# A change to a kernel

A Trainium2 kernel in Tile. Each change is traced through the code before it is run; then its result is given, and at the end why.

## The inputs

The reference program's inputs, by name, type and shape:

~~~text
L0_attn_a_x: float32 [2, 2048, 256]
L0_attn_a_gamma: float32 [256]
L0_attn_a_w_qkva: float32 [768, 256]
L0_attn_b_W_q: float32 [256, 1024]
L0_attn_b_W_k: float32 [256, 1024]
L0_attn_b_W_v: float32 [256, 1024]
L0_attn_b_W_o: float32 [1024, 256]
L0_ffn_W1: float32 [1024, 256]
L0_ffn_b1: float32 [1024]
L0_ffn_W2: float32 [256, 1024]
L0_ffn_b2: float32 [256]
~~~

## The kernel

This version passes the check below. Parts that the changes do not touch are left out, as marked.

~~~python
from contextlib import ExitStack
import concourse.bass as bass
import concourse.tile as tile
from concourse import mybir
from concourse.masks import make_identity, make_upper_triangular
from concourse._compat import with_exitstack
FP = mybir.dt.float32
AF = mybir.ActivationFunctionType
ALU = mybir.AluOpType
AX = mybir.AxisListType
P = 128
B, T, D = 2, 2048, 256
ND = D // P
FF = 4 * D
NF = FF // P
H, DK = 16, 64
NPR = H * DK // P
NCH = B * T // P
CPB = T // P
BC = 4
BT = BC * P
NBLK = T // BT
CH = 64
SQ = 32
NQ = P // SQ
HF, HB, HD, HK = NF // 2, BT // 2, D // 2, H * DK // 2
# ... lines 27 to 29 left out
def kernel_body(
    ctx: ExitStack,
    tc: tile.TileContext,
    x: bass.AP,
    gamma: bass.AP,
    wqkva_t: bass.AP,
    w_q: bass.AP,
    w_k: bass.AP,
    w_v: bass.AP,
    w_o: bass.AP,
    w1_t: bass.AP,
    b1: bass.AP,
    w2_t: bass.AP,
    b2: bass.AP,
    out: bass.AP,
):
    nc = tc.nc
    xf = x.rearrange("b t d -> (b t) d")
    of = out.rearrange("b t d -> (b t) d")
    const = ctx.enter_context(tc.tile_pool(name="const", bufs=1))
    psum_pool = ctx.enter_context(tc.tile_pool(name="psum", bufs=1, space=bass.MemoryType.PSUM))
    rings = {"ps": list(range(8))}
    def bank(shape, name, tag="ps"):
        ring = rings[tag]
        ring.append(ring.pop(0))
        return psum_pool.tile(shape, FP, tag=f"bank{ring[-1]}", bufs=1, name=name)
    def three_rings():
        order = rings["ps"]
        rings.update(ps=order[:4], uT=order[4:6], oT=order[6:])
# ... lines 59 to 83 stand in the diff
    for c in range(BC):
        g = blocks[0] + c
        (nc.scalar if c % 2 else nc.sync).dma_start(out=x_sb[:, g, :], in_=xf[g * P : (g + 1) * P, :])
    nc.scalar.dma_start(out=gam, in_=gamma)
    for part in (2, 1, 0):
        cols = slice(part * D, (part + 1) * D)
        nc.sync.dma_start(out=wqkva[:, :, cols], in_=wqkva_t[:, cols].rearrange("(c p) e -> p c e", p=P))
    nc.sync.dma_start(out=x_sb[:, blocks[1] : blocks[1] + BC, :], in_=rows(xf, blocks[1], BC))
    for c in range(ND):
        nc.sync.dma_start(out=w1[:, c, :], in_=w1_t[c * P : (c + 1) * P, :])
    nc.sync.dma_start(out=x_sb[:, blocks[2] : blocks[2] + BC, :], in_=rows(xf, blocks[2], BC))
    nc.sync.dma_start(out=w2, in_=w2_t.rearrange("(c p) e -> p c e", p=P))
    for g0 in blocks[3:]:
        nc.sync.dma_start(out=x_sb[:, g0 : g0 + BC, :], in_=rows(xf, g0, BC))
    for w_sb, w_in in ((wk, w_k), (wq, w_q), (wv, w_v), (wo, w_o)):
        nc.sync.dma_start(out=w_sb, in_=w_in.rearrange("(c p) e -> p c e", p=P))
    make_identity(nc, ident)
    mask = early.tile([P, P], FP, name="mask")
# ... lines 102 to 106 left out
    for c in range(2):
        r = slice(c * CH, (c + 1) * CH)
        nc.gpsimd.tensor_copy(mask2[r, :], mask[r, r])
    ones = early.tile([P, P], FP, name="ones")
# ... lines 111 to 114 left out
    def chunks(g0, n=BC):
        return list(range(g0, g0 + n))
    def norm_stats(pool, cs, rms=False, bias=False, between=None):
        n, g0 = len(cs), cs[0]
# ... lines 119 to 128 left out
        if rms:
            nc.vector.tensor_scalar(r, var, LN_EPS, RMS_EPS * RMS_EPS / D, ALU.add, ALU.mult)
# ... lines 131 to 140 left out
    def norm_rows(pool, cs, stats, xn=None, **kw):
        mv, rs, nb = stats
        if xn is None:
            xn = pool.tile([P, len(cs), D], FP, tag="xn", name=f"xn{cs[0]}", **kw)
        for c, g in enumerate(cs):
            if nb is None:
                nc.vector.tensor_scalar(
                    xn[:, c, :], x_sb[:, g, :], mv[:, c, 0:1], rs[:, c : c + 1],
                    ALU.subtract, ALU.mult,
# ... lines 150 to 156 left out
    def norm_turned(pool, cs, xn, rms=False, xnT=None, **kw):
        n, g0 = len(cs), cs[0]
        if xnT is None:
            xnT = pool.tile([P, ND, n * P], FP, tag="xnT", name=f"xnT{g0}", **kw)
# ... lines 161 to 182 left out
    def ternary_sum(pool, w, name, on_vector):
# ... lines 184 to 191 left out
        for k in range(n):
            size = pool.tile([P, D], FP, tag="abs", name=f"abs_{name}{k}")
            nc.scalar.activation(size, wf[:, k * D : (k + 1) * D], AF.Abs, accum_out=part[:, k : k + 1])
        return part
    def ternary_total(pool, part, name):
        tot = pool.tile([P, 1], FP, tag="tot", name=f"tot_{name}")
        nc.vector.tensor_reduce(tot, part, AX.X, ALU.add)
        return tot
    def ternary_scale(pool, w, tot, name):
        n = w.shape[1] * w.shape[2]
        pm = bank([P, 1], f"pm_{name}")
        nc.tensor.matmul(pm, lhsT=ones, rhs=tot, start=True, stop=True)
        hs = pool.tile([P, 1], FP, tag="hs", name=f"hs_{name}")
        nc.vector.tensor_scalar(hs, pm, 1.0 / (P * n), 1e-8, ALU.mult, ALU.max)
# ... lines 206 to 209 left out
    def ternary_part(pool, w, scale, part, name):
        hs, nhs = scale
        n = w.shape[1] * w.shape[2] // 4
        wf = w.rearrange("p c e -> p (c e)")[:, part * n : (part + 1) * n]
        t = pool.tile([P, n], FP, tag="t", name=f"t_{name}{part}")
        nc.vector.scalar_tensor_tensor(t, wf, hs, wf, ALU.is_gt, ALU.subtract)
        nc.vector.scalar_tensor_tensor(t, wf, nhs, t, ALU.is_lt, ALU.subtract)
        nc.gpsimd.tensor_tensor(wf, wf, t, ALU.subtract)
    def scan_part(pool, g0, n, xnT, e, last, between=None):
        nt = n * P
        ps = []
        for part in (2, 1, 0):
            pq = bank([P, BT], f"pq{g0}_{e}_{part}")
            col = part * D + e * P
            for d in range(ND):
                nc.tensor.matmul(
                    pq[:, :nt], lhsT=wqkva[:, d, col : col + P], rhs=xnT[:, d, :],
                    start=(d == 0), stop=(d == ND - 1),
# ... lines 228 to 232 left out
        a = pool.tile([P, BT], FP, tag="a", name=f"a{g0}_{e}")
        nc.scalar.activation(a[:, :nt], pa, AF.Sigmoid)
        sc = pool.tile([P, BT], FP, tag="sc", name=f"sc{g0}_{e}")
        nc.vector.tensor_tensor_scan(sc[:, :nt], a[:, :nt], pkv, last.get(e, 0.0), ALU.mult, ALU.add)
        end = pool.tile([P, 1], FP, tag="end", bufs=6, name=f"end{g0}_{e}")
        nc.gpsimd.tensor_copy(end, sc[:, nt - 1 : nt])
        last[e] = end
        y = pool.tile([P, BT], FP, tag="y", name=f"y{g0}_{e}")
        nc.vector.tensor_tensor(y[:, :nt], sc[:, :nt], pq, ALU.mult)
        return y
    def scan_add(g0, n, ys):
        for e, y in enumerate(ys):
            py = bank([P, BC, P], f"py{g0}_{e}")
# ... lines 246 to 248 left out
            nc.vector.tensor_tensor(xs, xs, py[:, :n, :], ALU.add)
    def ffn_weights_in():
        lo, hi = slice(0, HF * P), slice(HF * P, FF)
        A11, A12, A21, A22 = w1[:, 0, lo], w1[:, 1, lo], w1[:, 0, hi], w1[:, 1, hi]
        S1, S2, S3, S4 = w1_s[:, 0, :], w1_s[:, 1, :], A21, w1_s[:, 2, :]
        nc.gpsimd.tensor_tensor(S1, A21, A22, ALU.add)
        nc.gpsimd.tensor_tensor(S2, S1, A11, ALU.subtract)
        nc.gpsimd.tensor_tensor(S3, A11, A21, ALU.subtract)
        nc.gpsimd.tensor_tensor(S4, A12, S2, ALU.subtract)
    def ffn_weights_out(first):
        lo, hi = slice(0, HF), slice(HF, NF)
        l, r = slice(0, HD), slice(HD, D)
        B11, B12, B21, B22 = w2[:, lo, l], w2[:, lo, r], w2[:, hi, l], w2[:, hi, r]
        T1, T2, T3, T4 = w2_t3[:, 0], w2_t3[:, 1], B12, w2_t3[:, 2]
        if first:
            nc.gpsimd.tensor_tensor(T1, B12, B11, ALU.subtract)
        else:
# ... lines 266 to 279 stand in the diff
        T1, T2, T3, T4 = t[:, 0, :], t[:, 1, :], B12, t[:, 2, :]
        nc.gpsimd.tensor_tensor(T1, B12, B11, ALU.subtract)
        nc.gpsimd.tensor_tensor(T2, B22, T1, ALU.subtract)
        nc.gpsimd.tensor_tensor(T3, B22, B12, ALU.subtract)
        nc.gpsimd.tensor_tensor(T4, B21, T2, ALU.subtract)
    def ffn_rows(pool, g0, xnT, ts=None):
        if ts is None:
            t = pool.tile([P, 4, HB], FP, tag="xT", bufs=1, name=f"xT{g0}")
            ts = [t[:, i, :] for i in range(4)]
        l, r = slice(0, HB), slice(HB, BT)
        B11, B12, B21, B22 = xnT[:, 0, l], xnT[:, 0, r], xnT[:, 1, l], xnT[:, 1, r]
        T1, T2, T3, T4 = ts
        nc.gpsimd.tensor_tensor(T1, B12, B11, ALU.subtract)
        nc.gpsimd.tensor_tensor(T2, B22, T1, ALU.subtract)
        nc.gpsimd.tensor_tensor(T3, B22, B12, ALU.subtract)
        nc.gpsimd.tensor_tensor(T4, B21, T2, ALU.subtract)
        return xnT, ts
    def ffn_in(g0, rhs, hT, tags=("ps", "ps", "ps"), apart=False):
        xnT, (T1, T2, T3, T4) = rhs
        l, r = slice(0, HB), slice(HB, BT)
        lo, hi = slice(0, HF * P), slice(HF * P, FF)
        A11, A12, S3, A22 = w1[:, 0, lo], w1[:, 1, lo], w1[:, 0, hi], w1[:, 1, hi]
        S1, S2, S4 = w1_s[:, 0, :], w1_s[:, 1, :], w1_s[:, 2, :]
        B11, B21, B22 = xnT[:, 0, l], xnT[:, 1, l], xnT[:, 1, r]
        X, Y, Z = {}, {}, {}
        def product(at, a, name, tag, A, Bm):
            new = a not in at
            if new:
                at[a] = bank([P, 2, HB], f"h{name}{g0}_{a}", tag)
            for j in range(2):
                f = 2 * a + j
                nc.tensor.matmul(
                    at[a][:, j, :], lhsT=A[:, f * P : (f + 1) * P], rhs=Bm,
                    start=(new and j == 0), stop=True, skip_group_check=True,
                )
        def C(i, k, a):
            return hT[a + (2 if i == 2 else 0)][:, :, l if k == 1 else r]
        def gelu(i, k, a, src=None):
            for j in range(2):
                f = 2 * a + j + (HF if i == 2 else 0)
                out = C(i, k, a)[:, j, :]
                nc.scalar.activation(
                    out, out if src is None else src[:, j, :], AF.Gelu, bias=b1_sb[:, f : f + 1]
                )
        def p1(a):
            product(X, a, "x", tags[0], A11, B11)
            nc.scalar.copy(C(1, 1, a), X[a])
            if apart:
                nc.vector.tensor_tensor(C(1, 1, a), C(1, 1, a), Y[a], ALU.add)
        def p2(a):
            product(Y, a, "y", tags[1], A12, B21)
            if apart:
                return
            nc.vector.tensor_tensor(C(1, 1, a), C(1, 1, a), Y[a], ALU.add)
            if a == 1:
                gelu(1, 1, 0)
        def p6(a):
            product(X, a, "x", tags[0], S2, T2)
            nc.scalar.copy(C(1, 2, a), X[a])
            if apart:
                gelu(1, 1, a)
            elif a == 0:
                gelu(1, 1, 1)
        def p5(a):
            product(Z, a, "z", tags[2], S1, T1)
            nc.vector.tensor_copy(C(2, 2, a), Z[a])
        def p7(a):
            product(X, a, "x", tags[0], S3, T3)
            nc.vector.tensor_tensor(C(2, 2, a), C(2, 2, a), X[a], ALU.add)
            gelu(2, 2, a)
        def p3(a):
            product(Z, a, "z", tags[2], S4, B22)
# ... lines 352 to 369 left out
    def ffn_out(sums, g0, hT, store=False, tags=("ps", "ps", "ps")):
        l, r = slice(0, HB), slice(HB, BT)
        A11, A12 = [h[:, :, l] for h in hT[:2]], [h[:, :, l] for h in hT[2:]]
        A21, A22 = [h[:, :, r] for h in hT[:2]], [h[:, :, r] for h in hT[2:]]
        cl, cr = slice(0, HD), slice(HD, D)
        lo, hi = slice(0, HF), slice(HF, NF)
        B11, B21, B22, T3 = w2[:, lo, cl], w2[:, hi, cl], w2[:, hi, cr], w2[:, lo, cr]
        T1, T2, T4 = (w2_t3[:, i] for i in range(3))
        banks = {}
# ... lines 379 to 397 left out
        S1, S2 = room(), room()
# ... lines 399 to 402 left out
        S3, S4 = room(), room()
# ... lines 404 to 430 left out
    def run(steps, n=None):
        for _ in steps if n is None else zip(range(n), steps):
            pass
    def front(scan_pool, ffn_pool, tern_pool, then, later):
        last = [{} for _ in range(B)]
        units = [(blocks[0], 2), (blocks[0] + 2, 2)] + [(g0, BC) for g0 in blocks[1:]]
        st, xn, xnT, ys, fst, fn = {}, {}, {}, {}, {}, {}
# ... lines 438 to 442 left out
        def t_(u):
            xnT[u] = norm_turned(scan_pool, chunks(*units[u]), xn.pop(u), rms=True)
        def q_(u, e, between=None):
            g0, n = units[u]
            ys.setdefault(u, []).append(scan_part(scan_pool, g0, n, xnT[u], e, last[g0 // CPB], between))
        def a_(u):
            scan_add(*units[u], ys.pop(u))
        def fs_(i):
            fst[i] = norm_stats(ffn_pool, chunks(blocks[i]), bias=True)
        def fr_(i):
            fn[i] = norm_rows(ffn_pool, chunks(blocks[i]), fst.pop(i), bufs=1)
        def ft_(i):
            fn[i] = norm_turned(ffn_pool, chunks(blocks[i]), fn[i], bufs=1)
        def fw_(i):
            fn[i] = ffn_rows(ffn_pool, blocks[i], fn[i])
        def tern(w, scale, part):
            ternary_part(tern_pool, w, scale, part, "w1" if w is w1 else "w2")
        scales = {}
        def quarters_1():
            scales[1] = ternary_scale(tern_pool, w1, tot1, "w1")
            tern(w1, scales[1], 0)
            tern(w1, scales[1], 1)
        def quarters_2():
            scales[2] = ternary_scale(tern_pool, w2, tot2, "w2")
            tern(w2, scales[2], 0)
# ... lines 468 to 476 left out
        tot1 = ternary_total(tern_pool, ternary_sum(tern_pool, w1, "w1", True), "w1")
# ... lines 478 to 485 left out
        sum2 = ternary_sum(tern_pool, w2, "w2", False)
        s_(4)
        a_(1)
        tern(w1, scales[1], 2)
# ... lines 490 to 492 left out
        tern(w1, scales[1], 3)
        ffn_weights_in()
        tot2 = ternary_total(tern_pool, sum2, "w2")
# ... lines 496 to 501 left out
        tern(w2, scales[2], 1)
# ... lines 503 to 505 left out
        tern(w2, scales[2], 2)
        ft_(0)
        q_(4, 1)
        fw_(0)
        tern(w2, scales[2], 3)
        for i in range(len(blocks)):
            u = i + 4
            g0 = blocks[i]
# ... lines 514 to 519 stand in the diff
                ffn_weights_out(True)
                ffn_weights_out(False)
            elif i + 1 == len(blocks):
                then[0]()
            def middle():
                run(steps, 3)
                if u < len(units):
                    a_(u)
            def outputs():
                run(steps, 2)
# ... lines 530 to 533 left out
                if i > 0 and u + 1 < len(units):
                    r_(u + 1)
                run(steps, 2)
            def rest():
                nonlocal steps
                middle()
                run(steps)
                steps = ffn_out(hidden_sums(ffn_pool, g0), g0, hT)
# ... lines 542 to 546 left out
            run(steps, 1)
            if i + 1 < len(blocks):
# ... lines 549 to 553 left out
                elif i == 1:
# ... lines 555 to 557 left out
            run(steps, 2)
            if u + 1 < len(units):
                t_(u + 1)
            run(steps)
            if u + 1 < len(units):
                q_(u + 1, 0)
            if i + 2 < len(blocks):
                fs_(i + 2)
            if u + 2 < len(units):
# ... lines 567 to 573 stand in the diff
        steps = [(b, n) for n in range(CPB) for b in range(B)]
        d = [dict() for _ in steps]
        before = {}
        act, dve = nc.scalar.copy, nc.vector.tensor_copy
# ... lines 578 to 617 stand in the diff
            def product(self, at, i, tag=None):
                new = tag is not None
                shape = [P, NPR // 2, P] if self.nm == "qT" else [P, HK]
                if new:
                    setattr(self, at, bank(shape, f"h{self.nm}{self.n}_{at}", tag))
                to = getattr(self, at)
# ... lines 624 to 630 stand in the diff
                    nc.tensor.matmul(
                        to, lhsT=self.A[i], rhs=self.B[i], start=new, stop=True, skip_group_check=True
                    )
            def add(self, c, at):
                nc.vector.tensor_tensor(self.C[c], self.C[c], getattr(self, at), ALU.add)
            def go(self, *which):
                for i in which:
                    if i == 2:
                        self.product("Y", 2, "ps")
                    elif i == 1:
                        self.take()
                        self.product("X", 1, self.tag)
                        act(self.C[11], self.X)
                    elif i == 0:
                        self.add(11, "Y")
                    elif i == 5:
                        self.product("Z", 5, self.tag)
                        act(self.C[22], self.Z)
                    elif i == 6:
                        self.product("X", 6)
                        act(self.C[12], self.X)
                    elif i == 7:
                        self.product("X", 7)
                        self.add(22, "X")
                    elif i == 3:
                        self.product("Z", 3)
                        self.add(12, "Z")
# ... lines 658 to 666 stand in the diff
                    nc.tensor.transpose(pt[:, j, :], src(4 * g + j), ident)
                nc.vector.tensor_copy(t[:, 4 * g : 4 * g + 4, :], pt)
            d[s][nm] = t
        mask8 = mask2.unsqueeze(1).to_broadcast([P, NPR, CH])
        def products(s, left, nm):
            b, n = steps[s]
            banks = [bank([P, NPR, CH], f"h{nm}{b}_{n}_{h}") for h in range(2)]
            for p in range(NPR):
                for c in range(2):
                    for h in range(2):
                        nc.tensor.matmul(
                            banks[h][halves[c], p, :], lhsT=d[s][left][halves[h], p, halves[c]],
                            rhs=d[s]["qT"][halves[h], p, halves[c]], start=True, stop=True,
                        )
            d[s][nm] = pool.tile([P, 2, NPR, CH], FP, tag=nm, bufs=1, name=f"{nm}{b}_{n}")
            for h in range(2):
                nc.vector.tensor_tensor(d[s][nm][:, h], banks[h], mask8, ALU.mult)
        def inter(s, sums, nm):
            b, n = steps[s]
            banks = [bank([P, NPR, CH], f"h{nm}{b}_{n}_{c}", nm) for c in range(2)]
            for p in range(NPR):
                for c in range(2):
                    if d[s][sums][c] is None:
                        continue
                    for h in range(2):
                        nc.tensor.matmul(
                            banks[c][halves[h ^ c], p, :], lhsT=d[s][sums][c][halves[h], p, :],
                            rhs=d[s]["qT"][halves[h], p, halves[c]],
# ... lines 695 to 701 stand in the diff
                for c in range(2):
                    for h in range(2):
                        nc.tensor.matmul(
                            banks[c][halves[h ^ c], p, :], lhsT=d[s][nat][halves[c], feats(h, p)],
                            rhs=d[s][pm][halves[c], h, p, :],
# ... lines 707 to 716 stand in the diff
            prev = before.get((b, sums))
            last = n == CPB - 1
            banks = [bank([P, NPR, DK], f"h{sums}{b}_{n}_{c}") for c in range(1 if last else 2)]
            for p in range(NPR):
                for c in range(len(banks)):
                    for h in range(2):
                        nc.tensor.matmul(
                            banks[c][halves[h], p, :], lhsT=d[s][left][halves[c], feats(h, p)],
                            rhs=d[s][right][halves[c], feats(h, p)], start=True, stop=True,
                        )
            d[s][sums] = [prev]
            for c in range(len(banks)):
                t = state.tile([P, NPR, DK], FP, tag=f"{sums}{b}", bufs=3, name=f"{sums}{b}_{n}_{c}")
                if prev is None:
                    nc.vector.tensor_copy(t, banks[c])
                else:
                    nc.vector.tensor_tensor(t, prev, banks[c], ALU.add)
                d[s][sums].append(t)
                prev = t
            before[b, sums] = prev
        def outward(s, half):
            b, n = steps[s]
            if half == 0:
                d[s]["y"] = bank([P, D], f"hy{b}_{n}")
            py = d[s]["y"]
            for p in range(half * NPR // 2, (half + 1) * NPR // 2):
                nc.tensor.matmul(
                    py, lhsT=d[s]["oT"][:, p, :], rhs=wo[:, p, :],
                    start=(p == 0), stop=(p == NPR - 1),
                )
            if half == 1:
# ... lines 748 to 779 stand in the diff
        stats = norm_stats(norm_pool, pair(1), bias=True)
        k, q = Seven(0, "kN", "uT"), Seven(0, "qT", "oT")
        k.go(2, 1)
        q.go(2, 1)
        k.go(0, 5, 6)
        q.go(0, 5, 6)
# ... lines 786 to 792 stand in the diff
        v = Seven(0, "vN", "oT")
        v.go(2, 1)
        v.go(0, 5, 6)
# ... lines 796 to 802 stand in the diff
            inter(s, "S", "uT")
            products(s, "kT", "p1")
            if first and n + 2 < CPB:
                stats = norm_stats(norm_pool, pair(n + 2), bias=True)
            elif s == NS - 4:
                last.stats()
            elif s == NS - 2:
                last.second_stats()
            if s == 0:
                v.go(4)
                pairs[1] = norm_turned(norm_pool, pair(1), xn, bufs=1)
                pair_sums(1)
            if s % 2 == 1 and more:
                q, v = Seven(n + 1, "qT", "uT"), Seven(n + 1, "vN", "oT")
# ... lines 817 to 851 stand in the diff
                last.rows()
            elif s == NS - 1:
# ... lines 854 to 891 stand in the diff
    pairs = {}
    def pair(n):
        return [b * CPB + n for b in range(B)]
    def attention_stats():
        pairs[0] = norm_stats(norm_pool, pair(0), bias=True)
    def attention_rows():
        pairs[0] = norm_rows(norm_pool, pair(0), pairs[0])
    def attention_turned():
        pairs[0] = norm_turned(norm_pool, pair(0), pairs[0], bufs=1)
    class Last:
        g0 = blocks[0]
# ... lines 903 to 909 stand in the diff
        def rows(self, g0=None):
            g0 = self.g0 if g0 is None else g0
            self.xn = [norm_rows(norm_pool, chunks(g0 + c, 2), st) for c, st in zip((0, 2), self.st)]
        def second_stats(self):
            self.stats(blocks[1])
        def second_rows(self):
            self.rows(blocks[1])
# ... lines 917 to 925 stand in the diff
                self.steps = ffn_in(self.g0, self.rhs, self.hT, ("uT", "ps", "uT"), apart=True)
            for i in range(2):
                at = 2 * i + (0 if first else 1)
                self.hT[at] = self.room("kN" if first else "vN", [P, 2, BT], f"hT{at}_")
        def fill(self, n):
            run(self.steps, n)
        def out(self):
            if not hasattr(self, "outs"):
                sums = (self.room(tag, [P, HF, HB], f"hS{i}_") for i, tag in enumerate(("qT", "qT", "kN", "vN")))
                self.outs = ffn_out(sums, self.g0, self.hT, True, ("uT", "ps", "oT"))
            run(self.outs, 1)
# ... lines 937 to 939 left out
    with (
        tc.tile_pool(name="scan", bufs=2) as scan_pool,
        tc.tile_pool(name="ffn1", bufs=2) as ffn_pool,
        tc.tile_pool(name="tern", bufs=2) as tern_pool,
        tc.manual_schedule(engines=by_hand),
    ):
        warm = bank([P, P], "warm")
        for _ in range(12):
            nc.tensor.matmul(warm, lhsT=ones, rhs=ones, start=True, stop=True)
        table = scan_pool.tile([P, 1], FP, tag="table", name="table")
# ... lines 950 to 956 stand in the diff
    with tc.tile_pool(name="keep", bufs=3) as keep_pool:
# ... lines 958 to 968 stand in the diff
            for i, g0 in enumerate(blocks):
                more = i + 1 < len(blocks)
                if more:
                    g1 = blocks[i + 1]
                if i > 0:
                    hT = hidden(ffn_pool, g0)
                    steps = ffn_in(g0, rhs, hT, tags)
                    run(steps, 4)
                    if more:
                        st = norm_stats(ffn_pool, chunks(g1), bias=True)
                    run(steps)
                    steps = ffn_out(hidden_sums(ffn_pool, g0), g0, hT, True, tags)
                    run(steps, 1)
                    if more:
# ... lines 983 to 989 stand in the diff
                run(steps)
def kernel(**inputs):
    import numpy as _np
    import concourse.bacc as _bacc
    import concourse.tile as _tile
    from concourse import mybir as _mybir
    from concourse.bass_utils import run_bass_kernel_spmd as _run
    def given(name):
        return _np.asarray(inputs[name])
    laid_out = {
        "x": given("L0_attn_a_x"),
        "gamma": given("L0_attn_a_gamma").reshape(ND, P).T,
        "wqkva_t": given("L0_attn_a_w_qkva").T,
# ... lines 1003 to 1006 left out
        "w1_t": given("L0_ffn_W1").T,
        "b1": given("L0_ffn_b1").reshape(NF, P).T,
        "w2_t": given("L0_ffn_W2").T,
# ... lines 1010 to 1013 left out
    for name, a in laid_out.items():
        a = _np.ascontiguousarray(a)
        arrays[f"in_{name}_dram"] = a
        args.append(nc.dram_tensor(f"in_{name}_dram", a.shape, _mybir.dt.from_np(a.dtype), kind="ExternalInput").ap())
    out = nc.dram_tensor("out_0_dram", (B, T, D), _mybir.dt.float32, kind="ExternalOutput").ap()
# ... lines 1019 to 1022 left out
~~~

## The check

Each version is built for the chip and then run in the instruction-level simulator with its race detector on. The run must end, and the outputs must be finite and agree with the reference within bounds. A version can fail by a data race, a semaphore race, a deadlock, NaN or inf, wrong values, a read of memory that it has not written, or a refusal by the build. The simulator fills memory that was never written with NaN and refuses most reads of bytes that still belong to an earlier tile. Tile gives a tile its slot at its first write; tiles of one tag take their slots in the order in which the code first writes them, while other ready work may be reordered; a deadlock over slots is found when the kernel is built.

## Change 1, to the kernel above

~~~diff
--- before.py
+++ after.py
@@ -59,25 +59,26 @@
     x_sb = const.tile([P, NCH, D], FP, name="x_sb")
     b1_sb = const.tile([P, NF], FP, name="b1_sb")
     b2_sb = const.tile([P, D], FP, name="b2_sb")
-    w1 = const.tile([P, ND, FF], FP, name="w1")
-    w2 = const.tile([P, NF, D], FP, name="w2")
-    wq = const.tile([P, ND, H * DK], FP, name="wq")
-    wk = const.tile([P, ND, H * DK], FP, name="wk")
-    wv = const.tile([P, ND, H * DK], FP, name="wv")
+    wq = const.tile([P, ND, H * DK], FP, tag="wq", name="wq")
+    wk = const.tile([P, ND, H * DK], FP, tag="wk", name="wk")
+    wv = const.tile([P, ND, H * DK], FP, tag="wv", name="wv")
     wo = const.tile([P, NPR, D], FP, name="wo")
     ident = const.tile([P, P], FP, name="ident")
     mask2 = const.tile([P, CH], FP, name="mask2")
     mhalf = const.tile([P, BC], FP, name="mhalf")
-    w1_s = const.tile([P, 3, HF * P], FP, name="w1_s")
-    w2_t3 = const.tile([P, 3, HF, HD], FP, name="w2_t3")
-    wq_s = const.tile([P, 3, HK], FP, name="wq_s")
-    wk_t = const.tile([P, 3, HK], FP, name="wk_t")
-    wv_t = const.tile([P, 3, HK], FP, name="wv_t")
+    wq_t = const.tile([P, 3, HK], FP, tag="wq_t", name="wq_t")
+    wk_t = const.tile([P, 3, HK], FP, tag="wk_t", name="wk_t")
+    wv_t = const.tile([P, 3, HK], FP, tag="wv_t", name="wv_t")
     norm_pool = ctx.enter_context(tc.tile_pool(name="norm", bufs=2))
     front_ctx = ctx.enter_context(ExitStack())
     early = front_ctx.enter_context(tc.tile_pool(name="early", bufs=1))
     wqkva = early.tile([P, ND, 3 * D], FP, name="wqkva")
     gam = early.tile([P, ND], FP, name="gam")
+    w1 = early.tile([P, ND, FF], FP, name="w1")
+    w2 = early.tile([P, NF, D], FP, name="w2")
+    w1_s = early.tile([P, 3, HF * P], FP, name="w1_s")
+    w2_t3 = early.tile([P, 3, HF, HD], FP, name="w2_t3")
+    dram = ctx.enter_context(tc.tile_pool(name="dram", bufs=1, space=bass.MemoryType.DRAM))
     blocks = [b * CPB + k * BC for k in range(NBLK) for b in range(B)]
     def rows(ap, g0, n):
         return ap[g0 * P : (g0 + n) * P, :].rearrange("(c p) d -> p c d", p=P)
@@ -266,14 +267,15 @@
             nc.gpsimd.tensor_tensor(T2, B22, T1, ALU.subtract)
             nc.gpsimd.tensor_tensor(T3, B22, B12, ALU.subtract)
             nc.gpsimd.tensor_tensor(T4, B21, T2, ALU.subtract)
-    def weights_q():
-        lo, hi = slice(0, HK), slice(HK, H * DK)
-        A11, A12, A21, A22 = wq[:, 0, lo], wq[:, 1, lo], wq[:, 0, hi], wq[:, 1, hi]
-        S1, S2, S3, S4 = wq_s[:, 0, :], wq_s[:, 1, :], A21, wq_s[:, 2, :]
-        nc.gpsimd.tensor_tensor(S1, A21, A22, ALU.add)
-        nc.gpsimd.tensor_tensor(S2, S1, A11, ALU.subtract)
-        nc.gpsimd.tensor_tensor(S3, A11, A21, ALU.subtract)
-        nc.gpsimd.tensor_tensor(S4, A12, S2, ALU.subtract)
+    kept = {}
+    def ffn_weights_away():
+        for nm, w in (("w1", w1), ("w1_s", w1_s), ("w2", w2), ("w2_t3", w2_t3)):
+            kept[nm] = dram.tile(w.shape, FP, tag=f"d{nm}", name=f"d{nm}")
+            nc.sync.dma_start(out=kept[nm], in_=w)
+    def ffn_weights_back(nm, tag):
+        w = const.tile(kept[nm].shape, FP, tag=tag, name=f"{nm}_back")
+        nc.scalar.dma_start(out=w, in_=kept[nm])
+        return w
     def weights_kv(w, t):
         l, r = slice(0, HK), slice(HK, H * DK)
         B11, B12, B21, B22 = w[:, 0, l], w[:, 0, r], w[:, 1, l], w[:, 1, r]
@@ -514,6 +516,8 @@
             hT = hidden(ffn_pool, g0)
             if i > 2 and i - 3 < len(later):
                 later[i - 3]()
+            if i == 2:
+                ffn_weights_away()
             steps = ffn_in(g0, fn.pop(i), hT)
             run(steps, 4)
             if i == 0:
@@ -567,7 +571,7 @@
                 s_(u + 2)
             if u + 1 < len(units):
                 q_(u + 1, 1)
-    def attention(keep, pool, state, squares, last):
+    def attention(keep, pool, state, last):
         halves = [slice(0, CH), slice(CH, P)]
         def feats(h, p):
             return slice(p * P + h * DK, p * P + (h + 1) * DK)
@@ -578,40 +582,38 @@
         def pair_sums(n):
             x = pairs[n]
             S = pool.tile([P, 4, P], FP, tag="S", bufs=1, name=f"S{n}")
-            t = pool.tile([P, 4, P], FP, tag="T", bufs=1, name=f"T{n}")
             l, r = slice(0, P), slice(P, 2 * P)
             x11, x12, x21, x22 = x[:, 0, l], x[:, 1, l], x[:, 0, r], x[:, 1, r]
             for o, a, b_, op in (
                 (S[:, 0, :], x21, x22, ALU.add), (S[:, 1, :], S[:, 0, :], x11, ALU.subtract),
                 (S[:, 2, :], x11, x21, ALU.subtract), (S[:, 3, :], x12, S[:, 1, :], ALU.subtract),
-                (t[:, 0, :], x21, x11, ALU.subtract), (t[:, 1, :], x22, t[:, 0, :], ALU.subtract),
-                (t[:, 2, :], x22, x21, ALU.subtract), (t[:, 3, :], x12, t[:, 1, :], ALU.subtract),
             ):
                 nc.gpsimd.tensor_tensor(o, a, b_, op)
-            pairs[n] = x, S, t
+            pairs[n] = x, S
         class Seven:
             def __init__(self, n, nm, tag):
-                x, S, t = pairs[n]
+                x, S = pairs[n]
                 self.n, self.nm, self.tag = n, nm, tag
                 l, r = slice(0, P), slice(P, 2 * P)
                 lo, hi = slice(0, HK), slice(HK, 2 * HK)
-                w, c = {"qT": (wq, wq_s), "kN": (wk, wk_t), "vN": (wv, wv_t)}[nm]
-                x1, x2, x4 = x[:, 0, l], x[:, 1, l], x[:, 1, r]
-                ws = {1: w[:, 0, lo], 7: w[:, 0, hi], 4: w[:, 1, hi]}
-                if nm == "qT":
-                    self.A = {**ws, 2: w[:, 1, lo], 3: c[:, 2, :], 5: c[:, 0, :], 6: c[:, 1, :]}
-                    self.B = {1: x1, 2: x2, 3: x4, 4: t[:, 3, :], 5: t[:, 0, :], 6: t[:, 1, :], 7: t[:, 2, :]}
-                else:
-                    self.A = {1: x1, 2: x2, 4: x4, 3: S[:, 3, :], 5: S[:, 0, :], 6: S[:, 1, :], 7: S[:, 2, :]}
-                    self.B = {1: ws[1], 7: ws[7], 2: w[:, 1, lo], 3: ws[4], 4: c[:, 2, :], 5: c[:, 0, :], 6: c[:, 1, :]}
+                w, c = {"qT": (wq, wq_t), "kN": (wk, wk_t), "vN": (wv, wv_t)}[nm]
+                self.A = {
+                    1: x[:, 0, l], 2: x[:, 1, l], 4: x[:, 1, r],
+                    3: S[:, 3, :], 5: S[:, 0, :], 6: S[:, 1, :], 7: S[:, 2, :],
+                }
+                self.B = {
+                    1: w[:, 0, lo], 7: w[:, 0, hi], 2: w[:, 1, lo], 3: w[:, 1, hi],
+                    4: c[:, 2, :], 5: c[:, 0, :], 6: c[:, 1, :],
+                }
             def take(self):
                 shape = [P, NPR, P] if self.nm == "qT" else [P, H * DK]
-                o = [keep.tile(shape, FP, tag=self.nm, bufs=3, name=f"{self.nm}{b}_{self.n}") for b in range(B)]
+                bufs = 3 if self.nm == "kN" else 4
+                o = [keep.tile(shape, FP, tag=self.nm, bufs=bufs, name=f"{self.nm}{b}_{self.n}") for b in range(B)]
                 for b in range(B):
                     d[B * self.n + b][self.nm] = o[b]
                 if self.nm == "qT":
                     lo, hi = slice(0, NPR // 2), slice(NPR // 2, NPR)
-                    self.C = {11: o[0][:, lo, :], 12: o[1][:, lo, :], 21: o[0][:, hi, :], 22: o[1][:, hi, :]}
+                    self.C = {11: o[0][:, lo, :], 12: o[0][:, hi, :], 21: o[1][:, lo, :], 22: o[1][:, hi, :]}
                 else:
                     lo, hi = slice(0, HK), slice(HK, 2 * HK)
                     self.C = {11: o[0][:, lo], 12: o[0][:, hi], 21: o[1][:, lo], 22: o[1][:, hi]}
@@ -624,7 +626,7 @@
                 if self.nm == "qT":
                     for j in range(NPR // 2):
                         nc.tensor.matmul(
-                            to[:, j, :], lhsT=self.A[i][:, j * P : (j + 1) * P], rhs=self.B[i],
+                            to[:, j, :], lhsT=self.B[i][:, j * P : (j + 1) * P], rhs=self.A[i],
                             start=(new and j == 0), stop=True, skip_group_check=True,
                         )
                 else:
@@ -658,9 +660,9 @@
                     elif i == 4:
                         self.product("X", 4)
                         act(self.C[21], self.X)
-        def turned(src, s, nm):
+        def turned(src, s, nm, tag):
             b, n = steps[s]
-            t = pool.tile([P, NPR, P], FP, tag=nm, bufs=1, name=f"{nm}{b}_{n}")
+            t = pool.tile([P, NPR, P], FP, tag=tag, bufs=2, name=f"{nm}{b}_{n}")
             for g in range(2):
                 pt = bank([P, 4, P], f"h{nm}{b}_{n}_{g}")
                 for j in range(4):
@@ -695,7 +697,7 @@
                             start=(p == 0), stop=False, skip_group_check=True,
                         )
             d[s][nm + "b"] = banks
-        def intra(s, sums, nat, pm, nm, evict):
+        def intra(s, sums, nat, pm, nm):
             b, n = steps[s]
             banks = d[s][nm + "b"]
             for p in range(NPR):
@@ -707,10 +709,13 @@
                             start=(d[s][sums][c] is None and p == 0), stop=True,
                             skip_group_check=True,
                         )
-            t = pool.tile([P, NPR, P], FP, tag=nm, bufs=1, name=f"{nm}{b}_{n}")
-            evict(t[:, :, halves[0]], banks[0])
+        def evict(s, nm):
+            b, n = steps[s]
+            banks = d[s][nm + "b"]
+            t = pool.tile([P, NPR, P], FP, tag=nm, bufs=2 if nm == "uT" else 1, name=f"{nm}{b}_{n}")
+            act(t[:, :, halves[0]], banks[0])
             for h in range(2):
-                evict(t[halves[h], :, halves[1]], banks[1][halves[h ^ 1], :, :])
+                act(t[halves[h], :, halves[1]], banks[1][halves[h ^ 1], :, :])
             d[s][nm] = t
         def update(s, left, right, sums):
             b, n = steps[s]
@@ -748,32 +753,37 @@
                 xs = x_sb[:, b * CPB + n, :]
                 nc.vector.tensor_tensor(xs, xs, py, ALU.add)
                 d[s].clear()
-        def keys_out(s):
+        def turn_squares(s, nm, src):
             b, n = steps[s]
-            kS = pool.tile([P, NQ, SQ, NPR], FP, tag="uN", bufs=1, name=f"kS{b}_{n}")
-            nc.vector.transpose(
-                kS.rearrange("p b j q -> p b q j"), d[s]["kN"].rearrange("t (q b i) -> t b q i", q=NPR, b=NQ)
-            )
-            kD = squares.tile([NQ, SQ, NQ, SQ * NPR], FP, tag="kD", bufs=3, name=f"kD{b}_{n}")
-            nc.sync.dma_start(out=kD.rearrange("a i b c -> (a i) b c"), in_=kS.rearrange("p b j q -> p b (j q)"))
-            d[s]["kD"] = kD
-        def keys_in(s):
+            sq = pool.tile([P, NQ, SQ, NPR], FP, tag="sq", bufs=2, name=f"s{nm}{b}_{n}")
+            nc.vector.transpose(sq.rearrange("p b j q -> p b q j"), src)
+            dr = dram.tile([NQ, SQ, NQ, SQ * NPR], FP, tag=f"d{nm}", bufs=3, name=f"d{nm}{b}_{n}")
+            nc.sync.dma_start(out=dr.rearrange("a i b c -> (a i) b c"), in_=sq.rearrange("p b j q -> p b (j q)"))
+            d[s]["d" + nm] = dr
+        def turn_rows(s, nm):
             b, n = steps[s]
-            kR = pool.tile([P, P, NPR], FP, tag="p1", bufs=1, name=f"kR{b}_{n}")
+            raw = pool.tile([P, P, NPR], FP, tag="raw", bufs=2, name=f"r{nm}{b}_{n}")
             for b_ in range(NQ):
                 nc.sync.dma_start(
-                    out=kR[b_ * SQ : (b_ + 1) * SQ].rearrange("i (a j) q -> i a (j q)", a=NQ),
-                    in_=d[s]["kD"][:, :, b_, :].rearrange("a i c -> i a c"),
+                    out=raw[b_ * SQ : (b_ + 1) * SQ].rearrange("i (a j) q -> i a (j q)", a=NQ),
+                    in_=d[s]["d" + nm][:, :, b_, :].rearrange("a i c -> i a c"),
                 )
-            d[s]["kR"] = kR
-        def keys(s):
+            d[s]["r" + nm] = raw
+        def turn_end(s, nm):
             b, n = steps[s]
-            kT = pool.tile([P, NPR, P], FP, tag="kT", bufs=1, name=f"kT{b}_{n}")
-            act(kT, d[s]["kR"].rearrange("p t q -> p q t"))
-            d[s]["kT"] = kT
+            t = pool.tile([P, NPR, P], FP, tag=nm, bufs=1, name=f"{nm}{b}_{n}")
+            act(t, d[s]["r" + nm].rearrange("p t q -> p q t"))
+            d[s][nm] = t
+        def keys_out(s):
+            turn_squares(s, "kT", d[s]["kN"].rearrange("t (q b i) -> t b q i", q=NPR, b=NQ))
+        def units_out(s):
+            turn_squares(s, "uN", d[s]["uT"].rearrange("f q (b i) -> f b q i", b=NQ))
+        def units_end(s):
+            turn_end(s, "uN")
+            d[s]["uN"] = d[s]["uN"].rearrange("p a e -> p (a e)")
         def units(s):
             uT = d[s]["uT"]
-            turned(lambda p: uT[:, p, :], s, "uN")
+            turned(lambda p: uT[:, p, :], s, "uN", "raw")
             d[s]["uN"] = d[s]["uN"].rearrange("p a e -> p (a e)")
         NS = len(steps)
         pair_sums(0)
@@ -786,7 +796,7 @@
         xn = norm_rows(norm_pool, pair(1), stats)
         k.go(7, 3)
         keys_out(0)
-        keys_in(0)
+        turn_rows(0, "kT")
         q.go(7)
         k.go(4)
         q.go(3, 4)
@@ -796,7 +806,7 @@
         update(0, "kN", "kN", "S")
         v.go(7, 3)
         keys_out(1)
-        keys(0)
+        turn_end(0, "kT")
         for s in range(NS):
             first, n = s % 2 == 0, s // 2
             more = n + 1 < CPB
@@ -817,35 +827,53 @@
             if s == 1:
                 q.go(2)
                 v.go(2)
+                keys_out(s + 1)
+            elif s % 2 == 1 and s + 1 < NS:
+                keys_out(s + 1)
+            if s == 2:
+                k = Seven(n + 1, "kN", "uT")
+                k.go(2)
+            if s >= 3:
+                outward(s - 3, 1)
+            intra(s, "S", "kN", "p1", "uT")
             if s >= 2:
-                outward(s - 2, 1)
-            intra(s, "S", "kN", "p1", "uT", act)
-            if s > 0:
-                intra(s - 1, "M", "vN", "p2", "oT", dve)
+                intra(s - 2, "M", "vN", "p2", "oT")
             if s + 1 < NS:
-                keys_in(s + 1)
+                turn_rows(s + 1, "kT")
+            evict(s, "uT")
             if not more:
+                if s >= 2:
+                    evict(s - 2, "oT")
                 last.begin(first)
                 fill = last.fill
                 fill(2)
-                units(s)
+                units_end(s - 1)
+                if not first:
+                    units(s)
                 fill(2)
             elif first:
-                k = Seven(n + 1, "kN", "uT")
-                k.go(2, 1)
-                units(s)
-                k.go(0, 5, 6)
+                if s != 2:
+                    k = Seven(n + 1, "kN", "uT")
+                    k.go(2)
+                k.go(1)
+                if s >= 2:
+                    evict(s - 2, "oT")
+                    units_end(s - 1)
+                k.go(0, 5)
             else:
+                if s >= 2:
+                    evict(s - 2, "oT")
                 if s > 1:
                     q.go(2)
                     v.go(2)
                 q.go(1)
-                units(s)
                 v.go(1)
                 q.go(0, 5)
+                units_out(s)
                 v.go(0, 5)
                 q.go(6)
                 v.go(6)
+                units_end(s - 1)
             if first and n + 2 < CPB:
                 xn = norm_rows(norm_pool, pair(n + 2), stats)
             elif s == NS - 4:
@@ -854,38 +882,58 @@
                 last.second_rows()
             if s + 1 < NS:
                 update(s + 1, "kN", "kN", "S")
-            update(s, "uN", "vN", "M")
+            if s >= 1:
+                update(s - 1, "uN", "vN", "M")
+            if s == NS - 1:
+                update(s, "uN", "vN", "M")
+            elif first:
+                units_out(s)
             if not more:
                 fill(2)
             elif first:
-                k.go(7, 3)
+                k.go(6, 7, 3)
             else:
                 v.go(7)
                 q.go(7)
                 v.go(3, 4)
                 q.go(3)
             if s + 1 < NS:
-                keys(s + 1)
-            inter(s, "M", "oT")
-            products(s, "uT", "p2")
+                turn_end(s + 1, "kT")
+            if s >= 1:
+                inter(s - 1, "M", "oT")
+                products(s - 1, "uT", "p2")
             if not more:
                 fill(1)
             elif first:
                 k.go(4)
             else:
                 q.go(4)
+            if not first and s + 2 < NS:
+                keys_out(s + 2)
+            if s + 1 < NS:
+                turn_rows(s, "uN")
             if not first and n + 2 < CPB:
                 pairs[n + 2] = norm_turned(norm_pool, pair(n + 2), xn, bufs=1)
                 pair_sums(n + 2)
             elif s == NS - 3:
                 last.turned()
-            if s + 2 < NS:
-                keys_out(s + 2)
-            if s > 0:
-                outward(s - 1, 0)
+            if s == NS - 4:
+                last.weights("w1")
+            elif s == NS - 3:
+                last.weights("w2")
+            if s >= 2:
+                outward(s - 2, 0)
         last.out()
+        outward(NS - 3, 1)
+        intra(NS - 2, "M", "vN", "p2", "oT")
+        products(NS - 1, "uT", "p2")
+        evict(NS - 2, "oT")
+        last.out()
+        inter(NS - 1, "M", "oT")
+        outward(NS - 2, 0)
         outward(NS - 2, 1)
-        intra(NS - 1, "M", "vN", "p2", "oT", act)
+        intra(NS - 1, "M", "vN", "p2", "oT")
+        evict(NS - 1, "oT")
         last.out()
         outward(NS - 1, 0)
         outward(NS - 1, 1)
@@ -903,7 +951,7 @@
         def __init__(self, keep, pool):
             self.keep, self.pool = keep, pool
         def room(self, tag, shape, name):
-            return self.keep.tile(shape, FP, tag=tag, bufs=3, name=f"{name}{self.g0}")
+            return self.keep.tile(shape, FP, tag=tag, bufs=3 if tag == "kN" else 4, name=f"{name}{self.g0}")
         def stats(self, g0=None):
             g0 = self.g0 if g0 is None else g0
             self.st = [norm_stats(norm_pool, chunks(g0 + c, 2), bias=True) for c in (0, 2)]
@@ -917,9 +965,15 @@
         def turned(self):
             xnT = self.room("qT", [P, ND, BT], "xnT")
             norm_turned(None, chunks(self.g0), self.xn, xnT=xnT)
-            ts = [self.pool.tile([P, 2, HB], FP, tag=tag, bufs=1, name=f"x{tag}{self.g0}") for tag in ("S", "T")]
-            self.rhs = ffn_rows(None, self.g0, xnT, [t[:, i, :] for t in ts for i in range(2)])
+            ts = const.tile([P, 4, HB], FP, tag="wq_t", name="xT_last")
+            self.rhs = ffn_rows(None, self.g0, xnT, [ts[:, i, :] for i in range(4)])
             ffn_bias(self.g0)
+        def weights(self, nm):
+            nonlocal w1, w1_s, w2, w2_t3
+            if nm == "w1":
+                w1, w1_s = ffn_weights_back("w1", "wk"), ffn_weights_back("w1_s", "wk_t")
+            else:
+                w2, w2_t3 = ffn_weights_back("w2", "wv"), ffn_weights_back("w2_t3", "wv_t")
         def begin(self, first):
             if first:
                 self.hT = [None] * 4
@@ -950,7 +1004,7 @@
         nc.scalar.activation(table, ones[:, :1], AF.Sigmoid)
         front(
             scan_pool, ffn_pool, tern_pool, (attention_stats, attention_rows, attention_turned),
-            (lambda: weights_kv(wk, wk_t), weights_q, lambda: weights_kv(wv, wv_t)),
+            [(lambda w=w, t=t: weights_kv(w, t)) for w, t in ((wk, wk_t), (wq, wq_t), (wv, wv_t))],
         )
     front_ctx.close()
     three_rings()
@@ -958,11 +1012,10 @@
         with (
             tc.tile_pool(name="attn", bufs=1) as attn_pool,
             tc.tile_pool(name="state", bufs=1) as state_pool,
-            tc.tile_pool(name="squares", bufs=2, space=bass.MemoryType.DRAM) as squares_pool,
             tc.manual_schedule(engines=by_hand),
         ):
             last = Last(keep_pool, attn_pool)
-            attention(keep_pool, attn_pool, state_pool, squares_pool, last)
+            attention(keep_pool, attn_pool, state_pool, last)
         with tc.tile_pool(name="ffn2", bufs=1) as ffn_pool, tc.manual_schedule(engines=by_hand):
             tags = ("uT", "ps", "oT")
             steps = last.outs
@@ -983,7 +1036,7 @@
                         xn = norm_rows(ffn_pool, chunks(g1), st)
                 else:
                     xn = last.xn
-                run(steps, 4 if i > 0 else 3)
+                run(steps, 4 if i > 0 else 2)
                 if more:
                     rhs = ffn_rows(ffn_pool, g1, norm_turned(ffn_pool, chunks(g1), xn))
                     ffn_bias(g1)
~~~

### Trace

1. Hunks in order.
- 59: `w1`, `w2`, `w1_s`, `w2_t3` move from `const` to `early`; `wq`, `wk`, `wv` and the `_t` tiles get tags; `wq_s` becomes `wq_t`; a `dram` pool is entered on `ctx`.
- 266: `weights_q` goes; `ffn_weights_away` and `ffn_weights_back` park four weights in DRAM and reload them into `const` tags.
- 514: `ffn_weights_away()` at `i == 2`.
- 567, 578: no `squares`; tag `T` goes; qT uses the kN operand tables; bufs 4 for qT and vN; qT's C12 and C21 swap.
- 624: the qT matmul swaps `lhsT` and `rhs`.
- 658: `turned` takes a tag, bufs 2.
- 695, 707: `evict` splits from `intra`; uT bufs 2.
- 748: `turn_squares`, `turn_rows`, `turn_end` with tags `sq`, `raw`, `dkT`, `duN`.
- 786, 796: renames.
- 817, 854: the M side runs one step later; `keys_out` is added in two places; new tail.
- 903, 917: `room` bufs; `xT_last` on `wq_t`; `weights`.
- 950 to 983: `weights_kv` for wq; last run 3 to 2.

2. Is the new qT product right? With A the tokens (row block = batch) and B the weight, product i is A[i]ᵀ-rows times B[i]; `lhsT=self.B[i][:, j*P:(j+1)*P]`, `rhs=self.A[i]` gives its transpose, [128 features, 128 tokens], j = 0..3 over HK = 512. C12 is batch 0, high features: `o[0][:, hi, :]`. C21 is batch 1, low: `o[1][:, lo, :]`. `weights_kv(wq, wq_t)` writes the T set that `self.B` reads. The algebra matches.

3. Are the parked weights final? `ffn_weights_in()` precedes the loop, and `ffn_weights_out(True/False)` stand under `i == 0`. The copy at `i == 2` follows both. Reload sizes: `w1` 2·1024·4 = 8 KiB into `wk` (8 KiB); `w1_s` 3·512·4 = 6 KiB into `wk_t`; `w2` 8·256·4 = 8 KiB; `w2_t3` 3·4·128·4 = 6 KiB; `xT_last` 4 KiB into `wq_t`. With NS = 32, the last k (pair 15) ends with `k.go(4)` at s = 28, before `last.weights("w1")`; the last v and q end at s = 29 before `last.turned()` and `weights("w2")`. First use is `last.begin` at s = 30, after both. `dram` is entered on `ctx` after `early` and outlives `front_ctx.close()`; it is a different memory, and how the builder treats that nesting is not printed.

4. `keys_out` count. Odd s: `keys_out(s+1)` at the top, and `keys_out(s + 2)` at the end. s = 1 gives 2 and 3; s = 3 gives 4 and 5; s = 29 gives 30, 31. Each once. kN of pair n+1 is made at even s = 2n: at s = 0 `k.go(2)`, `go(1)`, `go(0,5)`, `go(6,7,3)`, `go(4)` complete pair 1 before s = 1. `turn_rows(s+1,"kT")` follows its `keys_out`. At s = 2, k is built early under `if s == 2`, and `if s != 2` skips the second build.

5. Slots of `raw` (2). Write order: rkT(0), rkT(1) at s = 0, ruN(0) at the end of s = 0, rkT(2) at s = 1. ruN(0) needs rkT(0) freed: `turn_end(0,"kT")` in the prologue. rkT(2) needs rkT(1) freed: `turn_end(1,"kT")` in s = 0. ruN(1), end of s = 1, needs ruN(0): `units_end(0)` mid s = 1. At s = 31 no rkT; `units(31)` takes `raw` while ruN(30) is live, with rkT(31) freed at s = 30. Two suffice.

6. `uN` (1 slot), `uT` (2), `kT`. `units_end(s-1)` precedes `update(s-1,"uN",...)` in each trip, and uN(s-2) was read in trip s-1. uT(s) is last read by `products(s,"uT","p2")` in trip s+1; `evict(s+2,"uT")` comes after. `units_out(s)` follows `evict(s,"uT")` in both branches; s = 30 uses `elif first`. `turn_rows(s,"uN")` follows it. The view `f q (b i) -> f b q i` of [128, 8, 128] is [128, 4, 8, 32], the same as the kN view; the result is row t, index (q, feature), which is uN. `p2` (1 slot): p2(s-1), written in trip s, is read by `intra(s-1)` in trip s+1 before p2(s). In the tail `products(31)` follows `intra(30)`.

7. Keep slots. vN(s) is last read by `intra(s,"M")` in trip s+2. At odd s, `v.go(1)` takes s+1 and s+2 after `intra(s-2)`; live s-1, s, s+1, s+2: four. qT(s) is last read by `products(s,"uT")` in trip s+1; at odd s live s-1, s, s+1, s+2: four. kN at even s: `intra(s,"S")` done, so s+1, s+2, s+3: three. Tail: xnT at s = 29 joins qT 29, 30, 31 (28 read just before): four. hT on vN at s = 31: 30, 31 and two. The sums on qT need two: at the tail qT30 was freed in trip 31, so xnT, 31 and one more; xnT's last read, `p3` with B22, lies in `ffn_in`, before the first `last.out()`. Sums on kN: two hT and one; vN30 must free for the vN sum, and which yields lie around those `room()` calls is left out. S3, S4 come later than S1, S2.

8. oT ring, two banks. At odd s, v uses ring `oT` for X and Z. Order: `inter(s-2,"M")` took both banks in trip s-1; `intra(s-2)` and `evict(s-2,"oT")` precede `v.go(1)` in the odd branch; v finishes with `v.go(3, 4)` before `inter(s-1,"M","oT")`. uT ring: `evict(s,"uT")` precedes `k.go(1)` and `q.go(1)`; `k.go(4)` ends before the next `inter(s+1,"S")`. Tail: `last.out()` uses `oT` as its third tag. The first call stands while inter(30) holds both oT banks; the second follows `evict(30)` and precedes `inter(31)`. Which of ffn_out's yields takes and frees that bank is left out. Call count: the old tail had two printed calls plus unseen ones, the new has one more, and 3 falls to 2, which agrees.

9. ps ring, four banks. `outward(s-2,0)` takes y at the end of trip s, finished by `outward(s-2,1)` in trip s+1. Between: inter (own ring), `products` takes two ps, and at s = 0 a norm_turned. At s = 1 no y is open, so `q.go(2)`, `v.go(2)` run early; at s = 2 none is open, hence the early `k.go(2)`. From s = 3, y plus two p1 banks stay under four. Y banks of q and v are freed by `go(0)` before `update` takes further banks. With k at even s, `k.go(0,5)` frees Y before the updates.

10. `d[s].clear()` occurs at `outward(s,1)` in trip s+3; every read of d[s] (last `evict(s,"oT")`, `outward(s,0)` in trip s+2) is earlier. M state bufs 3: prev, mid, end for batch b; `inter(s-1,"M")` reads them before `update(s+1)`. oT (1 slot): `outward(s-3,1)` precedes `evict(s-2,"oT")`.

11. Space: `const` drops 28 KiB; attention adds 8 KiB in keep, 4 (uT), 8 (`sq`), 8 (`raw`), less 2 (`T`): 26 KiB. The front total is unchanged.

12. No fault is found on the printed lines. The riskiest new access is the reload over `wk`, `wv`, ordered by `k.go(4)` and `v.go(3, 4)` preceding `last.weights`; next is the tail's oT bank use, partly unseen. The forecast is a pass.

Verdict before the run: it passes the check (chance of passing: 66 in 100).

### Result

The version failed with a data race.

~~~text
PsumBankConflict: PSUM bank conflict (core 0): PE WRITE(hoT1_15_0_14318) and the earlier PE WRITE(hoT1_15_0_14318) both use PSUM bank 4, partitions 64-95, and nothing orders them: the earlier instruction is PE instruction #10044 and engine PE is only synchronized with PE instructions through #10006. PSUM collision: two Tensor Engine matmuls from different row tiles (stationary operands at SBUF partitions 64 and 0, tiling mode 64x64) write the same PSUM bank quadrant (partitions 64-127 and 64-127) without ordering. The PE array runs different row tiles of one tiling mode concurrently; on trn2 this is NRT error 1004 (PSUM_COLLISION) at 4 or more fp32 columns per matmul and silently wrong sums at 1-2 columns.
Prior Instruction I-14349 :  PE Matmult out=[dt.float32@hoT1_15_0_14318_set+33216:[[512, 64], [1, 64]]] in=[dt.float32@qT1_15_13322_set+66432:[[1024, 64], [1, 64]], dt.float32@M1_14_1_13799_set+33216:[[512, 64], [1, 64]]] start_tensor_calc=False stop_tensor_calc=False tile_size=(64, 64) tile_position=(64, 64) 
Current Instruction I-14363 :  PE Matmult wait:S[DVE_49]>=997 out=[dt.float32@hoT1_15_0_14318_set+32768:[[512, 64], [1, 64]]] in=[dt.float32@p21_15_14295_set+512:[[1024, 64], [1, 64]], dt.float32@vN1_15_13330_set+64:[[1024, 64], [1, 64]]] start_tensor_calc=False stop_tensor_calc=True tile_size=(64, 64) tile_position=(0, 64) 
~~~

## Trying a fix

The message puts the earlier write at `tile_position=(64, 64)`: `inter(NS - 1, "M", "oT")`, p = 7, c = 0, h = 1. The current one, at (0, 64), is `intra(NS - 1, ...)`, p = 0, c = 0, h = 1. Both write partitions 64-127 of `hoT1_15_0`: `inter` takes its row tile from h, `intra` from c. Only a wait on results that follow `inter` orders them. In the loop `products` after `inter` supplies it, through the DVE write of `p2` that `intra` reads. The new tail calls `products(NS - 1, "uT", "p2")` before `inter`, so DVE_49>=997 covers PE only through #10006, short of #10044; `outward(NS - 2, ...)` waits on the older `evict`. A repair must put `products` behind `inter`, still before `intra`, as the loop does. The loop's S and M pairs and the prologue's printed calls show no such reversal.

~~~diff
--- before.py
+++ after.py
@@ -927,8 +927,8 @@
         outward(NS - 3, 1)
         intra(NS - 2, "M", "vN", "p2", "oT")
-        products(NS - 1, "uT", "p2")
         evict(NS - 2, "oT")
         last.out()
         inter(NS - 1, "M", "oT")
+        products(NS - 1, "uT", "p2")
         outward(NS - 2, 0)
         outward(NS - 2, 1)
~~~

The `p2` that `intra(NS - 1)` reads now comes from matmuls issued after all of `inter(NS - 1)`, so its DVE wait covers both row tiles. `p2` keeps one slot, free since `intra(NS - 2)`; `qT` is already held to `inter(NS - 1)`, and no later `evict` writes `uT`. The `ps` takes up to the next `y` keep their number; only their order with `last.out()` changes. The left-out steps of `ffn_out` and the code after this point, which the race hid, are the remaining risk. Chance of passing: 84 in 100.

The patched version passed the check.

The patched version passed, so the order `inter`, `products`, `intra` closes the race; it was not run on a chip. It cures the fault and keeps the rest of the change. Two words are too strong. "Only a wait on results that follow `inter`" is false: a wait on `inter`'s own last results would order them too. So "A repair must put `products` behind `inter`" names one place, not the sole one. That the new order of the `ps` takes around `last.out()` is safe rests partly on left-out lines of `ffn_out`, and is borne out only by the run.

## Why change 1 failed

The rule stands in the message and in the Trainium skill's "PSUM — Partial Sum Buffer": different row tiles of one tiling mode that write one bank and quadrant need synchronisation by software, and queue order does not supply it. Before the change the tail's last `inter` stood in the loop, followed by `products`. Matmuls complete in program order ("TensorE: Matmul & The Clock Gate"), so the wait for `p2` covered `inter` as well.

On a chip a true overlap gives error 1004, but eleven matmuls lie between the pair, eight of them full-array; whether the two would overlap there was not tried.

The trace in hindsight. Step 6 touched the line and closed on slots alone: "In the tail `products(31)` follows `intra(30)`." Step 8 followed the tail's oT banks only as a ring: "the second follows `evict(30)` and precedes `inter(31)`". No step asked what orders `inter` against `intra` inside one bank. The printed operands show the hazard: `lhsT=d[s][sums][c][halves[h], p, :]` against `lhsT=d[s][nat][halves[c], feats(h, p)]`, both into `banks[c][halves[h ^ c], p, :]`, use different row tiles whenever h ≠ c. Comparing the tail's order of calls with the loop's would have shown the lost wait.

Step 12's "No fault is found on the printed lines" and its forecast are therefore false, and so is its ranking of the weight reload as the riskiest access. Step 5 slips: `units_end(s - 1)` precedes `units(s)` at s = 31, so ruN(30)'s read is already issued; two slots still suffice. Step 7 miscounts the tail's qT slots: qT29 was freed in trip 30 and qT30 in trip 31, so beside xnT and qT31 two of the four are free, not one, and the two sums fit without xnT's slot. Step 8's "plus unseen ones" is false: the old tail is printed whole and has two `last.out()` calls, the new one three, which still agrees with 3 falling to 2. The 26 KiB of step 11 recounts correctly. The run of the patched version showed no second fault.

To carry over. When calls are reordered around matmuls that write one PSUM bank and quadrant from different row tiles, find the semaphore chain that orders them, often an incidental wait through another engine, and check that it still covers the earlier group in the loop and in a hand-written tail.
